# A change to a kernel

A Trainium2 kernel in Tile for eight cores. Each change is traced through the code before it is run; then its result is given, and at the end why.

## The reference

~~~python
import numpy as np
import jax
import jax.numpy as jnp
def _softmax(x, axis=-1):
    return jax.nn.softmax(x, axis=axis)
def _gelu(x):
    return jax.nn.gelu(x, approximate=True)
def _silu(x):
    return jax.nn.silu(x)
def _sigmoid(x):
    return jax.nn.sigmoid(x)
def _layernorm(x, axis=-1, eps=1e-05):
    m = jnp.mean(x, axis=axis, keepdims=True)
    v = jnp.var(x, axis=axis, keepdims=True)
    return (x - m) / jnp.sqrt(v + eps)
def _scatter_add(tgt, idx, src, axis=0):
    return tgt.at[idx].add(src)
def _segment_sum(src, seg, n):
    return jax.ops.segment_sum(src, seg, n)
kernel_name = 'mk_recurrent_d1_jaxref_r8_dbb3de'
def setup_float32(seed: int=0):
    np.random.seed(seed)
    _w = jnp.asarray
    def _L0_attn_setup():
        import jax, jax.numpy as jnp
        import numpy as np
        D_MODEL, NUM_HEADS, D_HEAD, SEQ, BATCH = (128, 16, 64, 512, 1)
        key = jax.random.key(0)
        ks = jax.random.split(key, 5)
        scale = 1.0 / np.sqrt(D_MODEL)
        x = jax.random.normal(ks[0], (BATCH, SEQ, D_MODEL), dtype=jnp.float32)
        W_K = jax.random.normal(ks[1], (NUM_HEADS, D_HEAD, D_MODEL), dtype=jnp.float32) * scale
        W_Q = jax.random.normal(ks[2], (NUM_HEADS, D_HEAD, D_MODEL), dtype=jnp.float32) * scale
        W_V = jax.random.normal(ks[3], (NUM_HEADS, D_HEAD, D_MODEL), dtype=jnp.float32) * scale
        W_O = jax.random.normal(ks[4], (D_MODEL, NUM_HEADS * D_HEAD), dtype=jnp.float32) * scale
        return {'x': x, 'W_K': W_K, 'W_Q': W_Q, 'W_V': W_V, 'W_O': W_O}
    _L0_attn_in = _L0_attn_setup()
    def _L0_ffn_setup():
        import jax, jax.numpy as jnp
        import numpy as np
        HIDDEN = 128
        INTER = 512
        key = jax.random.key(0)
        k1, k2, k3, k4, k5 = jax.random.split(key, 5)
        hidden_states = jax.random.normal(k1, (4, 256, HIDDEN), dtype=jnp.float32)
        W1 = jax.random.normal(k2, (HIDDEN, INTER), dtype=jnp.float32) * (1.0 / np.sqrt(HIDDEN))
        b1 = jax.random.normal(k3, (INTER,), dtype=jnp.float32) * 0.02
        W2 = jax.random.normal(k4, (INTER, HIDDEN), dtype=jnp.float32) * (1.0 / np.sqrt(INTER))
        b2 = jax.random.normal(k5, (HIDDEN,), dtype=jnp.float32) * 0.02
        return {'hidden_states': hidden_states, 'W1': W1, 'b1': b1, 'W2': W2, 'b2': b2}
    _L0_ffn_in = _L0_ffn_setup()
    _d = {'L0_attn_x': _L0_attn_in['x'], 'L0_attn_W_K': _L0_attn_in['W_K'], 'L0_attn_W_Q': _L0_attn_in['W_Q'], 'L0_attn_W_V': _L0_attn_in['W_V'], 'L0_attn_W_O': _L0_attn_in['W_O'], 'L0_ffn_W1': _L0_ffn_in['W1'], 'L0_ffn_b1': _L0_ffn_in['b1'], 'L0_ffn_W2': _L0_ffn_in['W2'], 'L0_ffn_b2': _L0_ffn_in['b2']}
    _x0 = _d['L0_attn_x']
    _d['L0_attn_x'] = jax.random.normal(jax.random.fold_in(jax.random.key(0), 1), (4, 1024, 128), dtype=_x0.dtype)
    del _x0
    return _d
def reference_float32(L0_attn_x, L0_attn_W_K, L0_attn_W_Q, L0_attn_W_V, L0_attn_W_O, L0_ffn_W1, L0_ffn_b1, L0_ffn_W2, L0_ffn_b2):
    def _L0_attn_ref(x, W_K, W_Q, W_V, W_O):
        import jax, jax.numpy as jnp
        import numpy as np
        D_MODEL, NUM_HEADS, D_HEAD, SEQ, BATCH = (128, 16, 64, 512, 1)
        B, S, D = x.shape
        d_head = W_K.shape[1]
        k = jnp.einsum('ihd,bpd->biph', W_K, x)
        q = jnp.einsum('ihd,bpd->biph', W_Q, x)
        v = jnp.einsum('ihd,bpd->biph', W_V, x)
        scores = jnp.einsum('biph,biqh->biqp', k, q)
        mask = jnp.tril(jnp.ones((S, S), dtype=x.dtype))
        scores_masked = jnp.tril(scores) - 10000000000.0 * (1.0 - mask)
        attn = jax.nn.softmax(scores_masked / np.sqrt(d_head), axis=-1)
        z = jnp.einsum('biph,biqp->biqh', v, attn)
        z_flat = jnp.transpose(z, (0, 2, 1, 3)).reshape(B, S, -1)
        out = jnp.einsum('df,bqf->bqd', W_O, z_flat)
        return out
    def _L0_ffn_ref(hidden_states, W1, b1, W2, b2):
        import jax, jax.numpy as jnp
        import numpy as np
        HIDDEN = 128
        INTER = 512
        h = jax.nn.relu(jnp.einsum('bsh,hi->bsi', hidden_states, W1) + b1)
        return jnp.einsum('bsi,ih->bsh', h, W2) + b2
    x = L0_attn_x
    xn = _layernorm(x, axis=-1)
    s = _L0_attn_ref(xn, L0_attn_W_K, L0_attn_W_Q, L0_attn_W_V, L0_attn_W_O)
    g = _silu(_L0_ffn_ref(xn, L0_ffn_W1, L0_ffn_b1, L0_ffn_W2, L0_ffn_b2))
    x = x + s * g
    return x
_drawn_inputs = setup_float32
def setup_float32(seed=0):
    import zlib
    import numpy as np
    out = dict(_drawn_inputs(seed))
    spreads = {}
    factors = {'L0_ffn_b1': 8.0, 'L0_ffn_b2': 8.0}
    for name, (base, spread) in spreads.items():
        noise = np.random.default_rng([zlib.crc32(name.encode()), seed]).standard_normal(out[name].shape)
        drawn = base * np.exp(spread * noise) if base else spread * noise
        out[name] = jnp.asarray(drawn.astype(out[name].dtype))
    for name, factor in factors.items():
        out[name] = (out[name] * factor).astype(out[name].dtype)
    return out
def setup_inputs():
    return {k: jnp.asarray(v).astype(jnp.bfloat16) for k, v in setup_float32(0).items()}
def reference(**inputs):
    out = reference_float32(**{k: v.astype(jnp.float32) for k, v in inputs.items()})
    return jax.tree.map(lambda v: v.astype(jnp.bfloat16), out)
~~~

## The kernel

This version passes the check below.

~~~python
import contextlib
import concourse.bass as bass
from concourse import mybir
from concourse.masks import make_identity
BF = mybir.dt.bfloat16
F32 = mybir.dt.float32
ACTF = mybir.ActivationFunctionType
ALU = mybir.AluOpType
ET = mybir.EngineType
def input_shard_spec():
    return {
        "L0_attn_x": (("core_a", "core_b"), None, None),
        "L0_attn_W_K": ("hbm", None, None),
        "L0_attn_W_Q": ("hbm", None, None),
        "L0_attn_W_V": ("hbm", None, None),
        "L0_attn_W_O": (None, "hbm"),
    }
def kernel(tc, ins, outs):
    nc = tc.nc
    x, out = ins["L0_attn_x"], outs[0]
    psum = bass.MemoryType.PSUM
    with (
        contextlib.ExitStack() as ctx,
        tc.tile_pool(name="const", bufs=1) as cp,
        tc.tile_pool(name="work", bufs=2) as wp,
        tc.tile_pool(name="pt", bufs=14) as ptp,
        tc.tile_pool(name="ps_s", bufs=2, space=psum) as ps_s,
        tc.tile_pool(name="ps_z", bufs=2, space=psum) as ps_z,
        tc.tile_pool(name="ps_m", bufs=2, space=psum) as ps_m,
        tc.manual_schedule(engines={ET.PE, ET.Activation, ET.DVE, ET.Pool}),
    ):
        every = [cp.tile([128, 8, 258 if jj == 3 else 256], BF, name=f"every{jj}") for jj in range(4)]
        minet = [cp.tile([128, 258 if jj == 3 else 256], BF, name=f"mine{jj}") for jj in range(4)]
        geve = cp.tile([128, 8, 512], BF, name="geve")
        pid = nc.gpsimd.partition_id()
        cc = ctx.enter_context(
            tc.collective(replica_groups=[list(range(8))], shared_outs=[e[:] for e in every] + [geve[:]], sems=5)
        )
        xs = cp.tile([128, 4, 2, 128], BF, name="xs")
        xv = x[0].rearrange("(j p t) d -> p j t d", p=128, t=2)
        wq = cp.tile([128, 4, 128], BF, name="wq")
        wk = cp.tile([128, 4, 128], BF, name="wk")
        wv = cp.tile([128, 4, 128], BF, name="wv")
        wo = cp.tile([128, 4, 128], BF, name="wo")
        w1 = cp.tile([128, 4, 128], BF, name="w1")
        w2 = cp.tile([128, 4, 128], BF, name="w2")
        b1 = cp.tile([128, 4], BF, name="b1")
        b2 = cp.tile([128, 128], BF, name="b2")
        def wview(name):
            return ins[name][:, :, :].rearrange("n h d -> (n h) d").rearrange("(c p) d -> p c d", p=128)
        wkv, wqv, wvv = wview("L0_attn_W_K"), wview("L0_attn_W_Q"), wview("L0_attn_W_V")
        nc.sync.dma_start(out=xs[:, 0], in_=xv[:, 0])
        nc.sync.dma_start(out=xs[:, 1], in_=xv[:, 1])
        nc.sync.dma_start(out=wk[:, 0], in_=wkv[:, 0])
        nc.sync.dma_start(out=wq[:, 0], in_=wqv[:, 0])
        nc.sync.dma_start(out=xs[:, 2], in_=xv[:, 2])
        nc.sync.dma_start(out=wv[:, 0], in_=wvv[:, 0])
        nc.sync.dma_start(out=xs[:, 3], in_=xv[:, 3])
        for w, v in ((wk, wkv), (wq, wqv), (wv, wvv)):
            nc.sync.dma_start(out=w[:, 1:4], in_=v[:, 1:4])
        nc.sync.dma_start(out=w1[:], in_=ins["L0_ffn_W1"][:, :].rearrange("h (c i) -> h c i", c=4))
        with nc.allow_non_contiguous_dma("small bias loads"):
            nc.sync.dma_start(out=b1[:], in_=ins["L0_ffn_b1"][:].rearrange("(c i) -> i c", c=4))
            nc.sync.dma_start(out=b2[:], in_=ins["L0_ffn_b2"][:].partition_broadcast(128))
        nc.sync.dma_start(out=w2[:], in_=ins["L0_ffn_W2"][:, :].rearrange("(c i) h -> i c h", c=4))
        nc.sync.dma_start(out=wo[:], in_=ins["L0_attn_W_O"][:, :].rearrange("d (c f) -> d c f", c=4))
        eps = cp.tile([128, 1], F32, name="eps")
        nc.vector.memset(eps[:], 1e-5)
        wz = cp.tile([128, 512], BF, name="wz")
        nc.vector.memset(wz[:], 0.0)
        ident = cp.tile([128, 128], BF, name="ident")
        make_identity(nc, ident[:])
        va = cp.tile([128, 8, 8, 65], BF, name="va")
        nc.gpsimd.memset(va[:, :, :, 64:65], 1.0)
        mv = cp.tile([128, 4, 2, 2], F32, name="mv")
        vpe = cp.tile([128, 4, 2], F32, name="vpe")
        cst = cp.tile([128, 3, 4, 2], F32, name="cst")
        nc.gpsimd.memset(cst[:, 0], 1e-5)
        nc.gpsimd.memset(cst[:, 1], -0.5)
        nc.gpsimd.memset(cst[:, 2], -1.0)
        rstd = cp.tile([128, 4, 2], F32, name="rstd")
        xn = cp.tile([128, 4, 2, 128], BF, name="xn")
        xh = cp.tile([128, 4, 2, 128], F32, name="xh")
        def ln_bn(j):
            sts = []
            for t in range(2):
                st = wp.tile([128, 6], F32, name="st", bufs=8)
                nc.vector.bn_stats(out=st[:], in_=xs[:, j, t])
                sts.append(st)
            return sts
        def ln_aggr(j, sts):
            for t in range(2):
                nc.vector.bn_aggr(out=mv[:, j, t], in_=sts[t][:])
        def ln_stat(j):
            ln_aggr(j, ln_bn(j))
        def ln_rstd(a, b):
            nc.gpsimd.tensor_tensor(out=vpe[:, a:b], in0=mv[:, a:b, :, 1], in1=cst[:, 0, a:b], op=ALU.add)
            nc.gpsimd.tensor_tensor(out=rstd[:, a:b], in0=vpe[:, a:b], in1=cst[:, 1, a:b], op=ALU.pow)
        def ln_sqrt(j):
            nc.scalar.activation(vpe[:, j : j + 1], mv[:, j : j + 1, :, 1], ACTF.Sqrt, bias=eps[:])
        def ln_recip(j):
            nc.vector.reciprocal(rstd[:, j : j + 1], vpe[:, j : j + 1])
        nb = cp.tile([128, 4, 2], F32, name="nb")
        def ln_norm_act(j):
            nc.gpsimd.tensor_tensor(out=nb[:, j], in0=mv[:, j, :, 0], in1=rstd[:, j], op=ALU.mult)
            nc.gpsimd.tensor_tensor(out=nb[:, j], in0=nb[:, j], in1=cst[:, 2, j], op=ALU.mult)
            for t in range(2):
                nc.scalar.activation(
                    xn[:, j, t], xs[:, j, t], ACTF.Identity, bias=nb[:, j, t : t + 1], scale=rstd[:, j, t : t + 1]
                )
        def ln_norm(j, eng):
            for t in range(2):
                eng.tensor_scalar(
                    out=xn[:, j, t], in0=xs[:, j, t], scalar1=mv[:, j, t, 0:1], scalar2=rstd[:, j, t : t + 1],
                    op0=ALU.subtract, op1=ALU.mult,
                )
        wkT = cp.tile([128, 4, 128], BF, name="wkT")
        wqT = cp.tile([128, 4, 128], BF, name="wqT")
        wvT = cp.tile([128, 4, 128], BF, name="wvT")
        woT = cp.tile([128, 4, 128], BF, name="woT")
        late = []
        def flush():
            while late:
                late.pop(0)()
        def evict(engine, dst, src):
            if engine == "act":
                nc.scalar.copy(dst, src)
            else:
                nc.vector.tensor_copy(dst, src)
                flush()
        def wtrans(jobs):
            n = sum(b - a for _, _, a, b, _, _ in jobs)
            p = ps_m.tile([128, n, 128], BF, name="wtp", tag="m")
            o = 0
            for src, dst, a, b, scale, engine in jobs:
                for c in range(a, b):
                    nc.tensor.transpose(p[:, o + c - a], src[:, c], ident[:])
                o += b - a
            o = 0
            for src, dst, a, b, scale, engine in jobs:
                if engine == "act":
                    nc.scalar.activation(dst[:, a:b], p[:, o : o + b - a], ACTF.Copy, scale=scale)
                else:
                    nc.vector.tensor_scalar(
                        out=dst[:, a:b], in0=p[:, o : o + b - a], scalar1=scale, scalar2=None, op0=ALU.mult
                    )
                o += b - a
        xnT = cp.tile([128, 1024], BF, name="xnT")
        kq = cp.tile([128, 4, 2, 1024], BF, name="kq")
        def xtrans(jj):
            p = ps_m.tile([128, 2, 128], BF, name="xtp", tag="m")
            for t in range(2):
                nc.tensor.transpose(p[:, t], xn[:, jj, t], ident[:])
            nc.vector.tensor_copy(
                xnT[:, jj * 256 : jj * 256 + 256].rearrange("d (p t) -> d t p", t=2), p[:]
            )
        def kqp(c, jj, e1="dve", e2="dve"):
            p = ps_m.tile([128, 2, 256], F32, name="kqp", tag="m")
            cols = slice(jj * 256, jj * 256 + 256)
            for k, w in enumerate((wkT, wqT)):
                nc.tensor.matmul(p[:, k], w[:, c], xnT[:, cols], start=(k == 0), stop=(k == 1), skip_group_check=True)
            if e1 == e2:
                evict(e1, kq[:, c, :, cols], p[:])
            else:
                evict(e1, kq[:, c, 0, cols], p[:, 0])
                evict(e2, kq[:, c, 1, cols], p[:, 1])
        def v0(jj, engine):
            p = ps_m.tile([128, 2, 128], F32, name="v0p", tag="m")
            for t in range(2):
                kt = 2 * jj + t
                nc.tensor.matmul(
                    p[:, t], xnT[:, kt * 128 : kt * 128 + 128], wvT[:, 0],
                    start=(t == 0), stop=(t == 1), skip_group_check=True,
                )
            evict(engine, va[:, 2 * jj : 2 * jj + 2, 0:2, 0:64], p[:].rearrange("p t (h e) -> p t h e", h=2))
        def vproj(c, half, engine="dve"):
            p = ps_m.tile([128, 4, 128], F32, name="vp", tag="m")
            for i in range(4):
                kt = 4 * half + i
                nc.tensor.matmul(
                    p[:, i], xnT[:, kt * 128 : kt * 128 + 128], wvT[:, c],
                    start=(i == 0), stop=(i == 3), skip_group_check=True,
                )
            evict(
                engine, va[:, 4 * half : 4 * half + 4, 2 * c : 2 * c + 2, 0:64],
                p[:].rearrange("p k (h e) -> p k h e", h=2),
            )
        avg = cp.tile([128, 128], BF, name="avg")
        nc.gpsimd.memset(avg[:], 1.0 / 128.0)
        xnh = cp.tile([128, 512], BF, name="xnh")
        hT = cp.tile([128, 4, 512], BF, name="hT")
        gm = cp.tile([128, 512], BF, name="gm")
        g = cp.tile([128, 2, 512], BF, name="g")
        def ffn_x():
            nc.gpsimd.tensor_copy(out=xnh[:], in_=xnT[:, bass.ds((pid % 2) * 512, 512)])
        def ffn_h(k):
            p = ps_m.tile([128, 512], F32, name="hp", tag="m")
            nc.tensor.matmul(p[:], w1[:, k], xnh[:], start=True, stop=True)
            nc.vector.tensor_scalar(
                out=hT[:, k], in0=p[:], scalar1=b1[:, k : k + 1], scalar2=0.0, op0=ALU.add, op1=ALU.max
            )
            flush()
        def ffn_y(jl):
            p = ps_m.tile([128, 2, 128], F32, name="yp", tag="m")
            nc.tensor.matmul(
                p[:], avg[:], b2[:].unsqueeze(1).to_broadcast([128, 2, 128]), start=True, stop=False, skip_group_check=True
            )
            for t in range(2):
                for k in range(4):
                    hv = hT[:, k, jl * 256 : jl * 256 + 256].rearrange("i (p t) -> i t p", t=2)
                    nc.tensor.matmul(
                        p[:, t], hv[:, t], w2[:, k], start=False, stop=(t == 1 and k == 3), skip_group_check=True
                    )
            th = wp.tile([128, 2, 128], F32, name="th")
            nc.scalar.activation(th[:], p[:], ACTF.Tanh, scale=0.5)
            nc.vector.scalar_tensor_tensor(
                out=gm[:, jl * 256 : jl * 256 + 256].rearrange("p (t d) -> p t d", t=2), in0=th[:], scalar=1.0,
                in1=p[:], op0=ALU.add, op1=ALU.mult,
            )
            flush()
        def g_send():
            inc = cc.remote_dma_broadcast_einops(geve[:], gm[:], remote_sem=cc.sems[4], repeat="R p f -> S p R f")
            cc.wait_inc(cc.sems[4], inc, acquire=[geve[:]])
        def g_take():
            nc.gpsimd.tensor_copy(out=g[:], in_=geve[:, bass.ds((pid // 2) * 2, 2), :])
        units = []
        for c in range(3):
            for jj in range(4):
                units.append((jj, c, [2 * jj, 2 * jj + 1], True))
                for k in range(0, 2 * jj, 2):
                    units.append((jj, c, [k, k + 1], False))
        D = lambda jj: (jj, 3, [2 * jj, 2 * jj + 1], True)
        O = lambda jj, k: (jj, 3, [k, k + 1], False)
        units += [D(2), D(1), D(0), O(2, 0), O(2, 2), O(1, 0), D(3), O(3, 0), O(3, 2), O(3, 4)]
        n = len(units)
        avseq = []
        for c in range(4):
            for jj in range(4) if c < 3 else (0, 2, 1, 3):
                grp = [u for u in range(n) if units[u][0] == jj and units[u][1] == c]
                if c < 3:
                    grp = grp[1:] + grp[:1]
                elif jj == 3:
                    grp = grp[1:3] + grp[:1] + grp[3:]
                for i, u in enumerate(grp):
                    avseq.append((u, i == 0, i == len(grp) - 1))
        pts = {}
        gsc = cp.tile([128, 4], F32, name="gsc")
        shift = cp.tile([128, 1], F32, name="shift")
        nc.gpsimd.memset(shift[:], -40.0)
        one = cp.tile([128, 128], BF, name="one")
        nc.gpsimd.memset(one[:], 1.0)
        def scores(u):
            jj, c, kts, diag = units[u]
            p = ps_s.tile([128, 2, 512], F32, name="sp", tag="s")
            for i, kt in enumerate(kts):
                q0 = 128 if (diag and i == 1) else 0
                w = 256 - q0
                for hh in range(2):
                    rows = slice(hh * 64, hh * 64 + 64)
                    nc.tensor.matmul(
                        p[:, hh, i * 256 : i * 256 + w],
                        kq[rows, c, 0, kt * 128 : kt * 128 + 128],
                        kq[rows, c, 1, jj * 256 + q0 : jj * 256 + 256],
                        start=(i == 0), stop=(i == 1), skip_group_check=True,
                    )
            pt = ptp.tile([128, 2, 512], BF, name="pt")
            w = 384 if diag else 512
            nc.scalar.activation(pt[:, :, 0:w], p[:, :, 0:w], ACTF.Exp, bias=shift[:], scale=gsc[:, c : c + 1])
            pts[u] = pt
            if u > 3:
                mask(u)
        def mask(u):
            pt = pts[u]
            if units[u][3]:
                v = pt[:].rearrange("p h (s q) -> p h s q", s=2)[:, :, :, 0:128]
                nc.gpsimd.affine_select(
                    out=v, in_=v, pattern=[[0, 2], [0, 2], [1, 128]], compare_op=ALU.is_ge, fill=0.0,
                    base=0, channel_multiplier=-1,
                )
        cur = {}
        rden = cp.tile([128, 4, 4, 2, 2], F32, name="rden")
        zsb = {}
        ztb = {}
        ok = cp.tile([128, 64], F32, name="ok")
        gok = cp.tile([128, 1], F32, name="gok")
        def certify():
            r = rden[:].rearrange("p c j t h -> p (c j t h)")
            nc.vector.tensor_scalar(out=ok[:], in0=r, scalar1=1e-30, scalar2=gok[:], op0=ALU.is_ge, op1=ALU.mult)
            nc.vector.scalar_tensor_tensor(out=ok[:], in0=r, scalar=1e30, in1=ok[:], op0=ALU.is_le, op1=ALU.mult)
            nc.vector.tensor_reduce(out=minet[3][:, 256:257], in_=ok[:], op=ALU.min, axis=mybir.AxisListType.X)
            nc.vector.tensor_copy(minet[3][:, 257:258], minet[3][:, 256:257])
        ga = [cp.tile([128, 2, 128], BF, name=f"ga{c}") for c in range(4)]
        gq = cp.tile([128, 4], F32, name="gq")
        gqb = cp.tile([128, 4], BF, name="gqb")
        def gate_a(c):
            p = ps_s.tile([128, 2, 512], F32, name="gap", tag="s")
            for hh in range(2):
                rows = slice(hh * 64, hh * 64 + 64)
                nc.tensor.matmul(p[:, hh, 0:128], wq[rows, c], wk[rows, c], start=True, stop=True)
            nc.vector.tensor_copy(ga[c][:], p[:, :, 0:128])
        def gate_b(c):
            p = ps_m.tile([128, 2, 128], F32, name="gbp", tag="m")
            for hh in range(2):
                nc.tensor.matmul(
                    p[:, hh], ga[c][:, hh], ga[c][:, hh], start=(hh == 0), stop=(hh == 1), skip_group_check=True
                )
            junk = wp.tile([128, 2, 128], F32, name="gjunk")
            nc.scalar.activation(junk[:], p[:], ACTF.Square, accum_out=gq[:, c : c + 1])
        def gate_c(c):
            nc.vector.tensor_copy(gqb[:, c : c + 1], gq[:, c : c + 1])
            p = ps_m.tile([128, 1], F32, name="gcp", tag="m")
            nc.tensor.matmul(p[:], one[:], gqb[:, c : c + 1], start=True, stop=True)
            nc.vector.tensor_scalar(
                out=gsc[:, c : c + 1], in0=p[:], scalar1=1700.0, scalar2=0.125, op0=ALU.is_le, op1=ALU.mult
            )
        def gate_all():
            nc.vector.tensor_reduce(out=gok[:], in_=gsc[:], op=ALU.min, axis=mybir.AxisListType.X)
            nc.vector.tensor_scalar(out=gok[:], in0=gok[:], scalar1=8.0, scalar2=None, op0=ALU.mult)
        def av(u, first, last):
            jj, c, kts, diag = units[u]
            if first:
                cur["z"] = ps_z.tile([128, 2, 2, 65], F32, name="zp", tag="z")
            z = cur["z"]
            pt = pts.pop(u)
            st = first
            for i, kt in enumerate(kts):
                for hh in range(2):
                    for t in range(2):
                        if diag and i == 1:
                            if t == 0:
                                continue
                            lhs = pt[:, hh, 256:384]
                        else:
                            lhs = pt[:, hh, i * 256 + t * 128 : i * 256 + t * 128 + 128]
                        nc.tensor.matmul(
                            z[:, t, hh], lhs, va[:, kt, 2 * c + hh], start=st, stop=last and i == 1,
                            skip_group_check=True,
                        )
                        st = False
            if last:
                if c not in zsb:
                    zsb[c] = wp.tile([128, 4, 2, 2, 64], BF, name="zs")
                r = rden[:, c, jj]
                nc.vector.reciprocal(r, z[:, :, :, 64])
                if c == 3 and jj == 3:
                    certify()
                late.append(
                    lambda: nc.vector.tensor_tensor(
                        out=zsb[c][:, jj], in0=z[:, :, :, 0:64],
                        in1=r.unsqueeze(3).to_broadcast([128, 2, 2, 64]), op=ALU.mult,
                    )
                )
        def ztrans(c, a, b):
            flush()
            if c not in ztb:
                ztb[c] = cp.tile([128, 4, 256], BF, name=f"zt{c}")
            p = ps_m.tile([128, b - a, 2, 128], BF, name="ztp", tag="m")
            for jj in range(a, b):
                for t in range(2):
                    nc.tensor.transpose(p[:, jj - a, t], zsb[c][:, jj, t].rearrange("p h e -> p (h e)"), ident[:])
            nc.vector.tensor_copy(ztb[c][:, a:b], p[:].rearrange("p j t q -> p j (t q)"))
        sems = list(cc.sems)
        ops = {}
        def outproj_a(jj):
            p = ps_m.tile([128, 2, 128], F32, name="op", tag="m")
            ops[jj] = p
            for c in range(3):
                for t in range(2):
                    zv = ztb[c][:, jj].rearrange("f (p t) -> f t p", t=2)
                    nc.tensor.matmul(
                        p[:, t], zv[:, t], woT[:, c], start=(c == 0 and t == 0), stop=False, skip_group_check=True
                    )
        def outproj_b(jj, send=True):
            p = ops.pop(jj)
            for t in range(2):
                zv = ztb[3][:, jj].rearrange("f (p t) -> f t p", t=2)
                nc.tensor.matmul(p[:, t], zv[:, t], woT[:, 3], start=False, stop=(t == 1), skip_group_check=True)
            sg = wp.tile([128, 2, 128], F32, name="sg")
            nc.vector.tensor_tensor(
                out=sg[:], in0=p[:],
                in1=g[:, jj // 2, (jj % 2) * 256 : (jj % 2) * 256 + 256].rearrange("p (t d) -> p t d", t=2), op=ALU.mult,
            )
            mine = minet[jj]
            nc.vector.tensor_tensor(
                out=mine[:, 0:256].rearrange("p (t d) -> p t d", t=2), in0=sg[:], in1=xh[:, jj], op=ALU.add
            )
            if not send:
                return
            inc = cc.remote_dma_broadcast_einops(every[jj][:], mine[:], remote_sem=sems[jj], repeat="R p f -> S p R f")
            cc.wait_inc(sems[jj], inc, acquire=[every[jj][:]])
        def finish(jj):
            ob = wp.tile([128, 4, 256], BF, name="ob", bufs=4)
            ev = every[jj][:, :, 0:256].rearrange("p (b h) f -> p b h f", h=2)
            ov = out[:, jj * 256 : jj * 256 + 256, :].rearrange("b (p t) d -> p b (t d)", t=2)
            for h in ((slice(0, 2), slice(2, 4)) if jj == 3 else (slice(0, 4),)):
                nc.vector.tensor_tensor(out=ob[:, h], in0=ev[:, h, 0], in1=ev[:, h, 1], op=ALU.add)
                nc.sync.dma_start(out=ov[:, h], in_=ob[:, h])
        warm = ps_z.tile([128, 512], F32, name="warm", tag="z")
        def dummy(k):
            for _ in range(k):
                nc.tensor.matmul(warm[:], wz[:, 0:128], wz[:], start=True, stop=True)
        dummy(7)
        ln_stat(0)
        ln_sqrt(0)
        st1 = ln_bn(1)
        ln_recip(0)
        ln_aggr(1, st1)
        ln_sqrt(1)
        ln_norm(0, nc.vector)
        ln_recip(1)
        wtrans([(wk, wkT, 0, 1, 1.0, "act"), (wq, wqT, 0, 1, 1.0, "act")])
        nc.scalar.preload_act_table_set("exp_and_others")
        xtrans(0)
        gate_a(0)
        ln_norm(1, nc.vector)
        dummy(1)
        gate_b(0)
        kqp(0, 0)
        xtrans(1)
        gate_c(0)
        wtrans([(wv, wvT, 0, 1, 1.0, "act")])
        st2 = ln_bn(2)
        scores(0)
        wtrans([(wk, wkT, 1, 4, 1.0, "act")])
        kqp(0, 1)
        ln_aggr(2, st2)
        ln_rstd(2, 3)
        ln_stat(3)
        v0(0, "dve")
        ln_norm(2, nc.vector)
        scores(1)
        ln_rstd(3, 4)
        scores(2)
        dummy(1)
        xtrans(2)
        ln_norm(3, nc.vector)
        kqp(0, 2)
        wtrans([(wq, wqT, 1, 4, 1.0, "act")])
        xtrans(3)
        scores(3)
        v0(1, "dve")
        kqp(0, 3)
        scores(4)
        kqp(1, 0)
        for u in (0, 1, 2, 3):
            mask(u)
        ffn_x()
        nc.gpsimd.tensor_scalar(out=xh[:], in0=xs[:], scalar1=0.5, scalar2=0.0, op0=ALU.mult, op1=ALU.add)
        zq = []
        state = {"a": 0, "s": 5}
        F = [
            lambda: v0(2, "dve"), lambda: kqp(1, 1),
            lambda: wtrans([(wv, wvT, 1, 4, 1.0, "act"), (wo, woT, 0, 4, 0.5, "act")]),
            lambda: v0(3, "dve"), lambda: gate_b(1), lambda: kqp(1, 2), lambda: gate_c(1), lambda: vproj(1, 0),
            lambda: kqp(1, 3), lambda: vproj(1, 1),
            lambda: ffn_h(0), lambda: gate_b(2), lambda: kqp(2, 0), lambda: gate_c(2), lambda: ffn_h(1), lambda: kqp(2, 1), lambda: ffn_h(2),
            lambda: kqp(2, 2), lambda: ffn_h(3), lambda: kqp(2, 3), lambda: vproj(2, 0), lambda: vproj(2, 1),
            lambda: gate_b(3), lambda: ffn_y(0), lambda: (gate_c(3), gate_all()), lambda: kqp(3, 0), lambda: ffn_y(1), lambda: kqp(3, 1), lambda: (kqp(3, 2), g_send()),
            lambda: kqp(3, 3), lambda: vproj(3, 0), lambda: (vproj(3, 1), g_take()),
        ]
        NF = [3, 3, 3, 3, 3, 3, 2, 2, 2, 3, 3, 2, 2]
        def pop():
            if F and state["f"] > 0:
                state["f"] -= 1
                F.pop(0)()
        gates = {5: 1, 9: 2, 15: 3}
        while state["s"] < 31:
            if state["s"] in gates:
                gate_a(gates.pop(state["s"]))
            lim = state["s"] - 2
            state["f"] = NF.pop(0) if NF else 0
            q, zq[:] = list(zq), []
            pop()
            k = 0
            while state["a"] < n and avseq[state["a"]][0] < lim and k < 2:
                u, first, last = avseq[state["a"]]
                av(u, first, last)
                state["a"] += 1
                k += 1
                if last:
                    zq.append(units[u][:2])
                if k == 1:
                    pop()
                    for jj, c in q:
                        if jj == 3:
                            ztrans(c, 0, 4)
                    q = []
            while F and state["f"] > 0:
                pop()
            flush()
            for _ in range(2):
                scores(state["s"])
                state["s"] += 1
        while F:
            pop() if state["f"] > 0 else F.pop(0)()
        todo = []
        fin = []
        def outb(jj):
            outproj_b(jj)
            fin.append(jj)
            if len(fin) > 2:
                finish(fin.pop(0))
        def step():
            if todo:
                todo.pop(0)()
        while state["a"] < n:
            s = state["s"]
            if s < n:
                scores(s)
                state["s"] += 1
            step()
            lim = s - 1 if s < n else n
            while state["a"] < n and avseq[state["a"]][0] < lim:
                u, first, last = avseq[state["a"]]
                av(u, first, last)
                state["a"] += 1
                if last:
                    flush()
                    jj, c = units[u][:2]
                    if c < 3:
                        if jj == 3:
                            todo.append(lambda c=c: ztrans(c, 0, 4))
                    else:
                        todo.append(lambda jj=jj: (ztrans(3, jj, jj + 1), outproj_a(jj)))
                        todo.append(lambda jj=jj: outb(jj))
            if len(todo) > 3:
                step()
        while todo:
            step()
        for jj in fin:
            finish(jj)
        fp = ps_m.tile([1, 8], F32, name="fp", tag="m")
        nc.tensor.matmul(fp[:], one[:, 0:1], every[3][:, :, 256], start=True, stop=True)
        fsum = cp.tile([1, 1], F32, name="fsum")
        nc.vector.tensor_reduce(out=fsum[:], in_=fp[:], op=ALU.add, axis=mybir.AxisListType.X)
        bad = cp.tile([1, 1], mybir.dt.int32, name="bad")
        nc.vector.tensor_scalar(out=bad[:], in0=fsum[:], scalar1=1023.5, scalar2=None, op0=ALU.is_lt)
        badv = nc.values_load(bad[0:1, 0:1], min_val=0, max_val=1)
        ctx.close()
        with tc.If(badv > 0):
            zf = cp.tile([128, 4, 8, 2, 64], BF, name="zf")
            tri = cp.tile([128, 1920], F32, name="tri")
            low = cp.tile([128, 1920], F32, name="low")
            nc.vector.memset(tri[:], 1.0)
            nc.gpsimd.affine_select(
                out=tri[:], in_=tri[:], pattern=[[-1, 1920]], compare_op=ALU.is_ge, fill=0.0, base=896,
                channel_multiplier=1,
            )
            nc.vector.tensor_scalar(out=low[:], in0=tri[:], scalar1=-1.0, scalar2=1e10, op0=ALU.add, op1=ALU.mult)
            kqh = cp.tile([64, 4, 2, 1024], BF, name="kqh")
            nc.sync.dma_start(out=kqh[:], in_=kq[64:128])
            with tc.For_i(0, 32) as it:
                c, qt = it // 8, it % 8
                for hh in range(2):
                    p = ps_s.tile([128, 1024], F32, name="fs", tag="s")
                    kv = (kqh[:] if hh else kq[0:64]).rearrange("r c k n -> r (c k n)")
                    for k0 in (0, 512):
                        nc.tensor.matmul(
                            p[:, k0 : k0 + 512], kv[:, bass.ds(c * 2048 + 1024 + qt * 128, 128)],
                            kv[:, bass.ds(c * 2048 + k0, 512)], start=True, stop=True,
                        )
                    sc = wp.tile([128, 1024], F32, name="fsc")
                    nc.vector.tensor_tensor(out=sc[:], in0=p[:], in1=tri[:, bass.ds(896 - qt * 128, 1024)], op=ALU.mult)
                    nc.vector.tensor_tensor(out=sc[:], in0=sc[:], in1=low[:, bass.ds(896 - qt * 128, 1024)], op=ALU.add)
                    mx = wp.tile([128, 1], F32, name="fmx")
                    nc.vector.tensor_reduce(out=mx[:], in_=sc[:], op=ALU.max, axis=mybir.AxisListType.X)
                    nc.vector.tensor_scalar(out=mx[:], in0=mx[:], scalar1=-0.125, scalar2=None, op0=ALU.mult)
                    pr = wp.tile([128, 1024], BF, name="fpr")
                    den = wp.tile([128, 1], F32, name="fden")
                    nc.scalar.activation(pr[:], sc[:], ACTF.Exp, bias=mx[:], scale=0.125, accum_out=den[:])
                    nc.vector.reciprocal(den[:], den[:])
                    tp = ps_m.tile([128, 8, 128], BF, name="ftp", tag="m")
                    for kt in range(8):
                        nc.tensor.transpose(tp[:, kt], pr[:, kt * 128 : kt * 128 + 128], ident[:])
                    pT = wp.tile([128, 8, 128], BF, name="fpT")
                    nc.vector.tensor_copy(pT[:], tp[:])
                    z = ps_z.tile([128, 64], F32, name="fz", tag="z")
                    for kt in range(8):
                        vv = va[:, kt].rearrange("p i e -> p (i e)")
                        nc.tensor.matmul(
                            z[:], pT[:, kt], vv[:, bass.ds((c * 2 + hh) * 65, 64)], start=(kt == 0), stop=(kt == 7)
                        )
                    zv = zf[:].rearrange("p c q h e -> p (c q h e)")
                    nc.vector.tensor_scalar(
                        out=zv[:, bass.ds(c * 1024 + qt * 128 + hh * 64, 64)], in0=z[:], scalar1=den[:], scalar2=None,
                        op0=ALU.mult,
                    )
            for c in range(4):
                zsb[c] = zf[:, c].rearrange("p (j t) h e -> p j t h e", t=2)
                ztrans(c, 0, 4)
            for jj in range(4):
                outproj_a(jj)
                outproj_b(jj, send=False)
            with tc.collective(replica_groups=[list(range(8))], shared_outs=[e[:] for e in every], sems=4) as c2:
                for jj in range(4):
                    inc = c2.remote_dma_broadcast_einops(
                        every[jj][:], minet[jj][:], remote_sem=c2.sems[jj], repeat="R p f -> S p R f"
                    )
                    c2.wait_inc(c2.sems[jj], inc, acquire=[every[jj][:]])
            for jj in range(4):
                finish(jj)
~~~

## The check

Each version is built for the chip and then run in the instruction-level simulator with its race detector on. The run must end, and the outputs must be finite and agree with the reference within bounds. A version can fail by a data race, a semaphore race, a deadlock, NaN or inf, wrong values, a read of memory that it has not written, or a refusal by the build. The simulator fills memory that was never written with NaN and refuses most reads of bytes that still belong to an earlier tile. Tile gives a tile its slot at its first write; tiles of one tag take their slots in the order in which the code first writes them, while other ready work may be reordered; a deadlock over slots is found when the kernel is built. The race detector takes semaphore waits and drains, with what follows from them, as order. Queue order serves between TensorE's matmuls and transposes, except in the row-tile case below; on another engine it does not order a compute instruction's write after an earlier compute instruction's read, whatever the distance. It also counts as data races, when nothing orders them, two engines on one PSUM bank and 32-partition quadrant, reads included; two matmuls from different row tiles of one tiling mode into one bank and quadrant; and two Pool instructions in which different Q7 cores both read or both write the same 16 partitions, the cores being counted from each operand's start partition. A wait on an engine's compute instruction covers its earlier compute instructions. Most reads of SBUF or PSUM bytes last written under another tensor's name are refused, padding included.

## Change 1, to the kernel above

~~~diff
--- before.py
+++ after.py
@@ -128,6 +128,14 @@
             else:
                 nc.vector.tensor_copy(dst, src)
                 flush()
+        gate = cp.tile([128, 4], F32, name="gate")
+        def wktrans():
+            p = ps_m.tile([128, 3, 128], BF, name="wktp", tag="m")
+            for c in range(1, 4):
+                nc.tensor.transpose(p[:, c - 1], wk[:, c], ident[:])
+            nc.vector.tensor_tensor(
+                out=wkT[:, 1:4], in0=p[:], in1=gate[:, 1:4].unsqueeze(2).to_broadcast([128, 3, 128]), op=ALU.mult
+            )
         def wtrans(jobs):
             n = sum(b - a for _, _, a, b, _, _ in jobs)
             p = ps_m.tile([128, n, 128], BF, name="wtp", tag="m")
@@ -159,7 +167,12 @@
             cols = slice(jj * 256, jj * 256 + 256)
             for k, w in enumerate((wkT, wqT)):
                 nc.tensor.matmul(p[:, k], w[:, c], xnT[:, cols], start=(k == 0), stop=(k == 1), skip_group_check=True)
-            if e1 == e2:
+            if c == 0:
+                nc.vector.tensor_scalar(
+                    out=kq[:, c, :, cols], in0=p[:], scalar1=gate[:, 0:1], scalar2=None, op0=ALU.mult
+                )
+                flush()
+            elif e1 == e2:
                 evict(e1, kq[:, c, :, cols], p[:])
             else:
                 evict(e1, kq[:, c, 0, cols], p[:, 0])
@@ -244,11 +257,10 @@
                 for i, u in enumerate(grp):
                     avseq.append((u, i == 0, i == len(grp) - 1))
         pts = {}
-        gsc = cp.tile([128, 4], F32, name="gsc")
-        shift = cp.tile([128, 1], F32, name="shift")
-        nc.gpsimd.memset(shift[:], -40.0)
         one = cp.tile([128, 128], BF, name="one")
         nc.gpsimd.memset(one[:], 1.0)
+        onef = cp.tile([128, 128], F32, name="onef")
+        nc.gpsimd.memset(onef[:], 1.0)
         def scores(u):
             jj, c, kts, diag = units[u]
             p = ps_s.tile([128, 2, 512], F32, name="sp", tag="s")
@@ -265,7 +277,7 @@
                     )
             pt = ptp.tile([128, 2, 512], BF, name="pt")
             w = 384 if diag else 512
-            nc.scalar.activation(pt[:, :, 0:w], p[:, :, 0:w], ACTF.Exp, bias=shift[:], scale=gsc[:, c : c + 1])
+            nc.scalar.activation(pt[:, :, 0:w], p[:, :, 0:w], ACTF.Exp, scale=0.125)
             pts[u] = pt
             if u > 3:
                 mask(u)
@@ -289,33 +301,36 @@
             nc.vector.scalar_tensor_tensor(out=ok[:], in0=r, scalar=1e30, in1=ok[:], op0=ALU.is_le, op1=ALU.mult)
             nc.vector.tensor_reduce(out=minet[3][:, 256:257], in_=ok[:], op=ALU.min, axis=mybir.AxisListType.X)
             nc.vector.tensor_copy(minet[3][:, 257:258], minet[3][:, 256:257])
-        ga = [cp.tile([128, 2, 128], BF, name=f"ga{c}") for c in range(4)]
+        ga = cp.tile([128, 2, 4, 128], BF, name="ga")
         gq = cp.tile([128, 4], F32, name="gq")
-        gqb = cp.tile([128, 4], BF, name="gqb")
-        def gate_a(c):
+        def gate_a(a, b):
             p = ps_s.tile([128, 2, 512], F32, name="gap", tag="s")
-            for hh in range(2):
-                rows = slice(hh * 64, hh * 64 + 64)
-                nc.tensor.matmul(p[:, hh, 0:128], wq[rows, c], wk[rows, c], start=True, stop=True)
-            nc.vector.tensor_copy(ga[c][:], p[:, :, 0:128])
+            for c in range(a, b):
+                for hh in range(2):
+                    rows = slice(hh * 64, hh * 64 + 64)
+                    nc.tensor.matmul(
+                        p[:, hh, (c - a) * 128 : (c - a) * 128 + 128], wq[rows, c], wk[rows, c],
+                        start=(c == a), stop=(c == b - 1), skip_group_check=True,
+                    )
+            nc.scalar.copy(
+                ga[:, :, a:b], p[:, :, 0 : (b - a) * 128].rearrange("p h (c e) -> p h c e", e=128)
+            )
         def gate_b(c):
             p = ps_m.tile([128, 2, 128], F32, name="gbp", tag="m")
             for hh in range(2):
                 nc.tensor.matmul(
-                    p[:, hh], ga[c][:, hh], ga[c][:, hh], start=(hh == 0), stop=(hh == 1), skip_group_check=True
+                    p[:, hh], ga[:, hh, c], ga[:, hh, c], start=(hh == 0), stop=(hh == 1), skip_group_check=True
                 )
             junk = wp.tile([128, 2, 128], F32, name="gjunk")
             nc.scalar.activation(junk[:], p[:], ACTF.Square, accum_out=gq[:, c : c + 1])
-        def gate_c(c):
-            nc.vector.tensor_copy(gqb[:, c : c + 1], gq[:, c : c + 1])
-            p = ps_m.tile([128, 1], F32, name="gcp", tag="m")
-            nc.tensor.matmul(p[:], one[:], gqb[:, c : c + 1], start=True, stop=True)
+        def gate_c(a, b):
+            p = ps_m.tile([128, 4], F32, name="gcp", tag="m")
+            nc.tensor.matmul(p[:, a:b], onef[:], gq[:, a:b], start=True, stop=True)
             nc.vector.tensor_scalar(
-                out=gsc[:, c : c + 1], in0=p[:], scalar1=1700.0, scalar2=0.125, op0=ALU.is_le, op1=ALU.mult
+                out=gate[:, a:b], in0=p[:, a:b], scalar1=40.0, scalar2=None, op0=ALU.is_le
             )
         def gate_all():
-            nc.vector.tensor_reduce(out=gok[:], in_=gsc[:], op=ALU.min, axis=mybir.AxisListType.X)
-            nc.vector.tensor_scalar(out=gok[:], in0=gok[:], scalar1=8.0, scalar2=None, op0=ALU.mult)
+            nc.vector.tensor_reduce(out=gok[:], in_=gate[:], op=ALU.min, axis=mybir.AxisListType.X)
         def av(u, first, last):
             jj, c, kts, diag = units[u]
             if first:
@@ -408,20 +423,20 @@
         ln_sqrt(1)
         ln_norm(0, nc.vector)
         ln_recip(1)
+        gate_a(0, 1)
         wtrans([(wk, wkT, 0, 1, 1.0, "act"), (wq, wqT, 0, 1, 1.0, "act")])
+        xtrans(0)
+        gate_b(0)
         nc.scalar.preload_act_table_set("exp_and_others")
-        xtrans(0)
-        gate_a(0)
         ln_norm(1, nc.vector)
         dummy(1)
-        gate_b(0)
+        gate_c(0, 1)
         kqp(0, 0)
         xtrans(1)
-        gate_c(0)
         wtrans([(wv, wvT, 0, 1, 1.0, "act")])
         st2 = ln_bn(2)
         scores(0)
-        wtrans([(wk, wkT, 1, 4, 1.0, "act")])
+        gate_a(1, 4)
         kqp(0, 1)
         ln_aggr(2, st2)
         ln_rstd(2, 3)
@@ -435,9 +450,15 @@
         xtrans(2)
         ln_norm(3, nc.vector)
         kqp(0, 2)
+        gate_b(1)
+        gate_b(2)
+        gate_b(3)
         wtrans([(wq, wqT, 1, 4, 1.0, "act")])
         xtrans(3)
         scores(3)
+        gate_c(1, 4)
+        wktrans()
+        gate_all()
         v0(1, "dve")
         kqp(0, 3)
         scores(4)
@@ -451,22 +472,19 @@
         F = [
             lambda: v0(2, "dve"), lambda: kqp(1, 1),
             lambda: wtrans([(wv, wvT, 1, 4, 1.0, "act"), (wo, woT, 0, 4, 0.5, "act")]),
-            lambda: v0(3, "dve"), lambda: gate_b(1), lambda: kqp(1, 2), lambda: gate_c(1), lambda: vproj(1, 0),
+            lambda: v0(3, "dve"), lambda: kqp(1, 2), lambda: vproj(1, 0),
             lambda: kqp(1, 3), lambda: vproj(1, 1),
-            lambda: ffn_h(0), lambda: gate_b(2), lambda: kqp(2, 0), lambda: gate_c(2), lambda: ffn_h(1), lambda: kqp(2, 1), lambda: ffn_h(2),
+            lambda: ffn_h(0), lambda: kqp(2, 0), lambda: ffn_h(1), lambda: kqp(2, 1), lambda: ffn_h(2),
             lambda: kqp(2, 2), lambda: ffn_h(3), lambda: kqp(2, 3), lambda: vproj(2, 0), lambda: vproj(2, 1),
-            lambda: gate_b(3), lambda: ffn_y(0), lambda: (gate_c(3), gate_all()), lambda: kqp(3, 0), lambda: ffn_y(1), lambda: kqp(3, 1), lambda: (kqp(3, 2), g_send()),
+            lambda: ffn_y(0), lambda: kqp(3, 0), lambda: ffn_y(1), lambda: kqp(3, 1), lambda: (kqp(3, 2), g_send()),
             lambda: kqp(3, 3), lambda: vproj(3, 0), lambda: (vproj(3, 1), g_take()),
         ]
-        NF = [3, 3, 3, 3, 3, 3, 2, 2, 2, 3, 3, 2, 2]
+        NF = [2, 3, 2, 2] + [2] * 9
         def pop():
             if F and state["f"] > 0:
                 state["f"] -= 1
                 F.pop(0)()
-        gates = {5: 1, 9: 2, 15: 3}
         while state["s"] < 31:
-            if state["s"] in gates:
-                gate_a(gates.pop(state["s"]))
             lim = state["s"] - 2
             state["f"] = NF.pop(0) if NF else 0
             q, zq[:] = list(zq), []
~~~

### Trace

1. Hunks in order.
 - New `gate` [128,4] F32. New `wktrans()`: tag "m", three transposes of wk chunks 1..3, evicted by DVE times `gate[:,1:4]`.
 - `kqp`: for c == 0 the eviction multiplies both K and Q by `gate[:,0:1]`.
 - `gsc` and `shift` go; `onef` F32 [128,128] arrives by a Pool memset.
 - `scores`: Exp now has no bias and scale 0.125.
 - `ga` becomes one tile [128,2,4,128]. `gate_a(a,b)` fills columns of one "s" tile and evicts on ACT. `gate_b` indexes the new `ga`. `gate_c(a,b)` is an fp32 matmul with threshold 40.0. `gate_all` reduces `gate` into `gok`.
 - Call order, list F, NF and the `gates` dict change.

2. `gate` and `wktrans`. `gate[:,0:1]` is written by `gate_c(0, 1)`, issued before `kqp(0, 0)`. `gate[:,1:4]` is written by `gate_c(1, 4)`, issued just before `wktrans()`. Both have a writer under that name before the first read. The DVE op has one PSUM input (bf16, 3·256 = 768 B, one bank) and one SBUF input, which the Trainium skill on PSUM allows (at most one tensor input from PSUM). wkT[:,1:4] is first read by `kqp(1, 0)`, issued after `wktrans()`. Closed.

3. `gate_a` banks. p is [128,2,512] F32: hh = 0 is one bank, hh = 1 the next. For (1,4), columns 0..383 are 1536 B. Each bank takes only its own row tile (rows 0-63 or 64-127), so does any bank see two row tiles? No: hh fixes both the rows and the bank. start holds only at c == a, so each bank's bits are cleared once, and later columns find their bits clear and overwrite. The ACT copy reads just the written columns. No fault here.

4. `gate_c`. `p[:, a:b]` is 1 or 3 fp32 columns; DVE reads exactly those. `onef` and `gq` are both F32; gq[:,c] comes from `accum_out` on ACT for c = 0 before the first call and for 1, 2, 3 before the second. `onef` is memset by Pool before the call sequence. Operands are legal.

5. Slots. Each new "m" tile is evicted by the op that follows its matmuls, so two slots turn over in order: gate_b(1), gate_b(2), gate_b(3), then wtrans. `gate_a(1, 4)` takes an "s" slot after scores(0); its ACT copy follows scores(0)'s Exp on the same engine. No cycle appears.

6. NF and F. F has 26 entries; NF has 13 entries summing to 9 + 18 = 27, and the loop runs 13 trips (s = 5, 7, …, 29). Cumulative pops: 2, 5, 7, 9, 11, 13, 15, 17, 19, ….
 - First: trip 1 pops v0(2) and kqp(1,1); unit 11 is scored on trip 4.
 - Middle: kqp(2,0) is entry 10, popped by trip 5; unit 20 comes on trip 8 (s = 19). kqp(2,3) is entry 16, popped by trip 8; unit 26 comes on trip 11.
 - Last: unit 30 (D(2)) comes on trip 13 and needs kqp(3,2), entry 23, popped on trip 12.
 - vproj(1,0), entry 6, is in by trip 3, before any av of c = 1. ffn_h(0..3) precede ffn_y(0), and g_take is the last entry, before any outproj_b.
 Every producer is issued before its reader.

7. Numerical range of the gate. Question: does the statistic lie below 40 on these inputs?
 - `gate_a` makes A = Wqᵀ·Wk per head, from 64-row blocks with entry variance 1/128. An entry of A has variance 64/128² = 1/256, so ‖A‖² = 16384/256 = 64, spread over rank 64.
 - `gate_b` forms AᵀA and squares its entries; the sum is Σσ⁴. With Σσ² ≈ 64 over at most 64 values, Σσ⁴ ≥ 64²/64 = 64 per head. For Gaussian 64×128 factors the mean of σ⁴ is about 1.5 + 1.5 − 1 = 2, giving about 128.
 - junk covers hh = 0 and 1, so gq summed over the 128 partitions by `onef` is about 256 per c, and not below about 128.
 The former bound 1700.0 admitted 256. The new `scalar1=40.0 … is_le` gives 0. A bound of 40 suits one σ⁴ (16·σ ≤ 40, σ about 2.5), but the sum over 64 values in two heads cannot be that small here. Thus `gate` is 0 in all four columns, on every core.

8. What follows. For c = 0, kq[:,0] = p·0 = 0 for both K and Q. For c = 1..3, wkT = 0 and so K = 0. Scores are 0, Exp gives 1, denominators are positive and finite. `gok` = min(gate) = 0, so `ok` = 0 in `certify()`, column 256 of minet[3] is 0, `fsum` is 0 < 1023.5, and `bad` = 1: the `tc.If(badv > 0)` branch runs.

9. Does that branch restore the result? It reads `kq`: `kqh` is loaded from `kq[64:128]`, and `kv` from `kq[0:64]` or `kqh`. Before the change the gate scaled only the Exp, so kq held true K and Q. Now the K half holds zeros (Q too for c = 0). sc = 0·tri + low: 0 on and below the diagonal, −1e10 above. mx = 0, and the softmax is uniform over the causal prefix. Nothing in the branch recomputes kq. va is intact, so z is the plain prefix mean, finite.

10. Size of the error. True logits have standard deviation about ‖A‖/8 = 8/8 = 1, so real weights are far from uniform. s has scale √(1024/128) ≈ 2.8 times z, so in early rows (effective count a few) s is off by order 1; multiplied by g, the output moves by a tenth or more against x of order 1. Late rows move less.

11. Weighing. The builds, orders and slots in steps 2 to 6 close. The certain fault, on every schedule, is the 40.0 bound meeting a statistic near 256, which zeroes K itself and leaves the fallback with no true keys. The expected failure is finite but wrong output; the remaining doubt is how loose the bounds are.

Verdict before the run: it gives wrong values (chance of passing: 7 in 100).

### Result

The version gave wrong values.

~~~text
AssertionError: relative error 1.475326e-01 > 2e-2
assert 0.1475325808659233 < 0.02
~~~

## Trying a fix

Steps 7 to 9 found it: relative error 1.475326e-01 against 2e-2 follows from `scalar1=40.0` rejecting a statistic near 256. The repair tried here is a bound that admits these weights, 1700.0, and true keys in `kq` whenever the `badv` branch runs after a zero gate.

~~~diff
--- before.py
+++ after.py
@@ -328,5 +328,5 @@
             nc.tensor.matmul(p[:, a:b], onef[:], gq[:, a:b], start=True, stop=True)
             nc.vector.tensor_scalar(
-                out=gate[:, a:b], in0=p[:, a:b], scalar1=40.0, scalar2=None, op0=ALU.is_le
+                out=gate[:, a:b], in0=p[:, a:b], scalar1=1700.0, scalar2=None, op0=ALU.is_le
             )
         def gate_all():
@@ -566,4 +566,9 @@
             )
             nc.vector.tensor_scalar(out=low[:], in0=tri[:], scalar1=-1.0, scalar2=1e10, op0=ALU.add, op1=ALU.mult)
+            nc.vector.memset(gate[:], 1.0)
+            wktrans()
+            for c in range(4):
+                for jj in range(4):
+                    kqp(c, jj)
             kqh = cp.tile([64, 4, 2, 1024], BF, name="kqh")
             nc.sync.dma_start(out=kqh[:], in_=kq[64:128])
~~~

A statistic near 256 passes 1700.0, so `gate` is 1, K stays true and the branch is skipped. Logits near 1 need no shift; an overflowing denominator gives reciprocal 0, which `certify()` rejects. In the branch, `gate` becomes 1 and `wktrans` and `kqp` rebuild `kq` from intact `wk`, `wqT` and `xnT`. The new risk is building those instructions inside the If; it looks small. Chance of passing: 87 in 100.

The patched version passed the check.

The pass confirms that the patched version builds, with the rebuild inside the If, and agrees with the reference; it was not run on a chip. It cures the fault. Neither hunk was tested alone, and with `gate` at 1 the rebuild likely never executed, so the pass does not show that the branch now restores the result. The scaling and batched gate stay, but without `shift` a statistic under 1700.0 no longer bounds Exp, so overflow is left to `certify()`. Putting `gate` back on the Exp scale would also spare `kq`.

## Why change 1 failed

The deciding rule comes from the kernel's own code: where a guard's failure sends the work to a fallback, the guard must leave the fallback's inputs whole, or the fallback must rebuild them. A bound that ordinary inputs exceed gives wrong values only where that rule is broken, since a sound fallback gives the right ones.

Before the change the rule held, and the bound admitted these weights. `gate_c` compared with 1700.0, and its result `gsc` scaled only the Exp, so `kq` kept true K and Q for the `tc.If(badv > 0)` branch whatever the gate said. The change undid both at once: the bound fell below what these weights give, and `gate` became a factor of K, and for c = 0 of Q too, with nothing in the branch to rebuild them. The arithmetic follows from the code, and a chip would compute the same wrong output (not run).

The trace in hindsight. The verdict was right. Step 7 decided it, and steps 8 and 9 carry it to the output: the zero gate reaches K itself, and the fallback rereads `kq`.

Step 6 has one slip, which does not matter to the result: it puts `kqp(3,2)`, entry 23, on trip 12, but the cumulative pops reach 23 on trip 11. Its totals hold: the new list prints 2 + 1 + 3 + 2 + 5 + 5 + 5 + 3 = 26 entries by line, and 2 + 3 + 2 + 2 = 9 with nine twos makes 27. The order it concludes holds too, since unit 30 comes on trip 13.

The result settles the doubt about how loose the bounds are. Step 10's "a tenth or more" agrees with the measured error. The pass of the patched version bears out that the orders, slots and builds of steps 2 to 6 hid no second fault that the check meets.

To carry over. When a guard's output is moved from a side scale onto the data itself, recompute the guarded statistic for the test's inputs against the new bound, and check that the fallback still has unscaled data to read.
